# A change to a kernel

A Trainium2 kernel in raw Bass. Each change is traced through the code before it is run; then its result is given, and at the end why.

## The inputs

From the reference program:

~~~python
kernel_name = 'mk_gnn_resnorm_d2_gnn_r32_786f76'
~~~

The reference program's inputs, by name, type and shape:

~~~text
x: float32 [3125, 160]
src: int32 [103125]
dst: int32 [103125]
edge_attr_10: float32 [103125, 10]
edge_attr_4: float32 [103125, 4]
edge_attr_64: float32 [103125, 64]
node_vec1: float32 [3125, 1]
node_vec1_n2: float32 [3125, 1]
node_vec1_n3: float32 [3125, 1]
L0_gnn_lin1_ws: float32 [64, 64]
L0_gnn_lin1_wv: float32 [32, 32]
L0_gnn_fc_w1: float32 [64, 64]
L0_gnn_fc_w2: float32 [64, 224]
L0_gnn_sc_ws: float32 [64, 96]
L0_gnn_sc_wv: float32 [32, 32]
L0_gnn_lin2_ws: float32 [96, 96]
L0_gnn_lin2_wv: float32 [128, 32]
L1_gnn_Ws_sc_a: float32 [64, 64]
L1_gnn_Wv_sc_a: float32 [32, 32]
L1_gnn_Ws_sc_c: float32 [64, 64]
L1_gnn_Wv_sc_c: float32 [32, 32]
L1_gnn_Ws_l1_a: float32 [64, 64]
L1_gnn_Wv_l1_a: float32 [32, 32]
L1_gnn_Ws_l1_c: float32 [64, 64]
L1_gnn_Wv_l1_c: float32 [32, 32]
L1_gnn_W_fc1: float32 [10, 100]
L1_gnn_W_fc2: float32 [100, 192]
L1_gnn_Ws_l2_a: float32 [96, 96]
L1_gnn_Wv_l2_a: float32 [96, 96]
L1_gnn_Ws_l2_c: float32 [96, 96]
L1_gnn_Wv_l2_c: float32 [96, 96]
L1_gnn_Ws_l3: float32 [96, 64]
L1_gnn_Wv_l3: float32 [96, 32]
~~~

## The kernel

This version passes the check below. Parts that the changes do not touch are left out, as marked.

~~~python
import math
from contextlib import ExitStack
import concourse.bass as bass
from concourse import mybir
from concourse.alu_op_type import AluOpType as ALU
F32 = mybir.dt.float32
I32 = mybir.dt.int32
ACT = mybir.ActivationFunctionType
AX = mybir.AxisListType
P = 128
TILE = 128
GROUP = 2 * TILE
Q = 4
ITER = Q * GROUP
PAIR = 2 * GROUP
WIN = 32
NB = 5
S, V = 64, 32
D = S + 3 * V
EPS = 1e-5
INV_SQRT = lambda d: 1.0 / float(d) ** 0.5
class Layer:
    def __init__(self, vector_products, hidden, chunks):
        self.k = vector_products
        self.wn = 2 * S + V * self.k
        self.hidden = hidden
# ... lines 27 to 40 stand in the diff
    L0 = Layer(3, 64, [(S, P, slice(1, 4), 0), (S + P, P, slice(1, 4), 3), (S + 2 * P, 96, slice(0, 1), 6),
# ... lines 42 to 51 stand in the diff
        def sem(name):
            return ctx.enter_context(nc.semaphore(name))
        acc = sb("acc", [P, n_pad * U0])
        attr = sb("attr", [P, n_tiles, 4])
        rel = sb("rel", [P, n_pairs, 4])
        first = sb("first", [P, n_pairs], I32)
        flag = sb("flag", [P, 8], I32)
# ... lines 59 to 73 stand in the diff
        idx = sb("idx", [P, 2, 2 * Q], I32)
        prod = sb("prod", [P, Q, 2, L0.pn])
        rows = sb("rows", [P, Q, 2, D])
        hot = sb("hot", [P, 2, 4, WIN])
        whot = sb("whot", [P, 2, 4, WIN, 4])
        stage = sb("stage", [P, 2, U0 * P])
        xs = sb("xs", [S, NB, P])[:]
        xv = sb("xv", [96, NB, P])[:]
        xs_flat, xv_flat = (a.rearrange("p t n -> p (t n)") for a in (xs, xv))
# ... lines 83 to 90 stand in the diff
        tv = sb("tv", [96, NB, 2, P])[:]
        h_out = sb("h_out", [P, NB, D])[:]
        base = sb("base", [P, NB, D])[:]
        gates = sb("gates", [P, NB, 96])
        coef = sb("coef", [P, n_steps, 3, NB])
# ... lines 96 to 101 stand in the diff
        pre_ps = ps[:, 0:NB * 256].rearrange("p (t c) -> p t c", t=NB)
        turned = ps[:, 3 * 512:3 * 512 + NB * 3 * P].rearrange("p (t k c) -> p t k c", t=NB, k=3)
        LIN_BANKS = (7, 0, 1, 2, 7)
# ... lines 105 to 111 stand in the diff
        first_spread = sem("first_spread")
        setup_step = sem("setup_step")
        far_found = sem("far_found")
# ... lines 115 to 127 stand in the diff
        n1_lin, n1_lin_used, n1_stored = sem("n1_lin"), sem("n1_lin_used"), sem("n1_stored")
        n2_in, n2_staged, n2_tile, n2_scaled = sem("n2_in"), sem("n2_staged"), sem("n2_tile"), sem("n2_scaled")
        n2_summed, n2_out, n2_stored = sem("n2_summed"), sem("n2_out"), sem("n2_stored")
        var_ready = [sem("n1_var"), sem("n2_var")]
        std_ready = [sem("n1_std"), sem("n2_std")]
        chain = [sem("n1_chain"), sem("n2_chain")]
        passed = sem("passed")
        block = ctx.enter_context(nc.Block())
        def wait(eng, s, value):
            if not isinstance(value, int) or value > 0:
                eng.wait_ge(s, value)
        def hold(eng, s, value):
# ... lines 140 to 150 stand in the diff
            end = count - 1 if peel_last else count
            if end > first:
                with eng.Fori(first, end) as i:
                    body(i)
            if peel_last:
                body(count - 1)
        def spread(ap, axis, n):
            ap = ap.unsqueeze(axis)
# ... lines 159 to 201 stand in the diff
            (r1[96:128, R1S + 256:R1S + 384], comp[64:96, 0:128]),
            (r1[0:32, R1S + 384:R1S + 512], comp[64:96, 0:128]),
            (r1[0:64, R1W:R1W + 64], comp[0:64, 128:192]),
        ]
        for k in range(3):
# ... lines 207 to 213 stand in the diff
        first_f = setup[0:1, 3 * n_tiles:3 * n_tiles + n_pairs]
        o = 3 * n_tiles + n_pairs
        far_max = setup[:, o:o + 1]
        far_row = setup[0:1, o + 1:o + 2]
# ... lines 218 to 234 stand in the diff
            (r0[:, R0B:R0C].rearrange("p (k m c) -> p k m c", k=3, m=2)[:, :, 1], c0 * INV_SQRT(128)),
            (r0[:, R0C:R0D], c0 * INV_SQRT(128)), (r0[:, R0D:R0D + 96], c0 * INV_SQRT(96)),
# ... lines 237 to 243 stand in the diff
            ap = ap[bass.ds(j, 1)]
            return ap.rearrange("o p c -> (o p) c" if len(ap.shape) == 3 else "o p t c -> (o p) t c")
        def step_rows(dram):
            return dram.rearrange("(j t p) c -> j p t c", t=NB, p=P)
        def coef_of(table, j, m):
# ... lines 249 to 262 stand in the diff
            link(dve.tensor_reduce(stat[:, 0], z, AX.X, ALU.add))
            link(dve.tensor_scalar(stat[:, 1], stat[:, 0], 1.0 / D, None, ALU.mult))
            link(dve.tensor_tensor(z, z, spread(stat[:, 1], 2, D), ALU.subtract))
            link(dve.tensor_tensor(scratch, z, z, ALU.mult))
# ... lines 267 to 269 left out
        def deviation(act, l, j):
            act.wait_ge(var_ready[l], j + 1)
            act.activation(stat[:, 1], stat[:, 2], ACT.Sqrt, bias=eps[:], scale=1.0 / D).then_inc(std_ready[l], 1)
        class Link:
            def __init__(self, eng, s, start):
                self.eng, self.s, self.start, self.n = eng, s, start, 0
            def __call__(self, ins_):
                self.n += 1
                ins_.then_inc(self.s, 1)
                self.eng.wait_ge(self.s, self.start + self.n)
        class Edge:
            def __init__(self, n):
                self.loaded = sem(f"e{n}_loaded")
                self.mixed = sem(f"e{n}_mixed")
                self.hidden = sem(f"e{n}_hidden")
                self.weights = sem(f"e{n}_weights")
                self.index = [sem(f"e{n}_index{p}") for p in range(2)]
                self.rows = [sem(f"e{n}_rows{q}") for q in range(Q)]
                self.hot = sem(f"e{n}_hot")
                self.whot = sem(f"e{n}_whot")
                self.prod = sem(f"e{n}_prod")
# ... lines 291 to 295 left out
        def edge_loads(sp, l):
            e = edge[l]
            used = P if l == 0 else 10
            cols = ITER // 2 if l == 0 else ITER
            def nodes(i, par):
                sp.dma_start(idx[:, par], at(ins["src"], i)).then_inc(e.index[par], 16)
            def features(i):
                s = at(edge_feats[l], i)
                if l == 0:
                    sp.dma_start(edge_in[:, 0:512], s).then_inc(e.loaded, 16)
                else:
                    sp.dma_start(edge_in[0:10, 0:512], s[0]).then_inc(e.loaded, 16)
                    sp.dma_start(edge_in[32:42, 0:512], s[1]).then_inc(e.loaded, 16)
            def body(i, par):
                hold(sp, e.mixed, i)
                features(i)
                for q in range(Q):
                    hold(sp, e.rows[q], 32 * i)
                nodes(i + 1, par)
# ... lines 315 to 323 left out
        def edge_gathers(pool, l):
            e = edge[l]
            def body(i, par):
                hold(pool, e.index[par], 8 * i + 16 - 8 * par)
                for q in range(Q):
                    hold(pool, e.prod, i * Q + q - Q + 1)
                    for h in range(2):
                        pool.indirect_dma_start(
# ... lines 332 to 338 stand in the diff
            scale = INV_SQRT(64) if l == 0 else 1.0
            def body(i):
                act.wait_ge(e.mixed, i + 1)
                for q in range(Q):
                    wait(act, e.weights, (i - 1) * Q + q + 1)
                    act.activation(hidden[:, q * wide:(q + 1) * wide], hid_ps[:, q * wide:(q + 1) * wide], ACT.Silu,
                                   scale=scale).then_inc(e.hidden, 1)
# ... lines 346 to 349 left out
        def edge_tensor(pe, l, layer, general):
# ... lines 351 to 353 left out
            def mix(i):
                pe.wait_ge(e.loaded, loads * i + loads)
                wait(pe, e.hidden, Q * i)
                if l == 0:
                    pe.matmul(bank[0], w1_0[:], edge_in[:, 0:512], start=True, stop=True).then_inc(e.mixed, 1)
# ... lines 359 to 362 left out
            def radial(i, q):
                pe.wait_ge(e.hidden, i * Q + q + 1)
                wait(pe, e.prod, i * Q + q - 1)
                w = weights_of(q)
                for h in range(2):
                    if l == 0:
                        r = slice(64 * h, 64 * h + 64)
                        mm = pe.matmul(w[:, h, 0:layer.wn], hidden[r, q * P:(q + 1) * P], w2_0[r], start=True,
                                       stop=True)
                    else:
                        c = (2 * q + h) * P
                        mm = pe.matmul(w[:, h, 0:layer.wn], hidden[:, c:c + P], w2_1[:], start=True, stop=True)
                mm.then_inc(e.weights, 1)
            def sums(q, slot):
                o = bank[4 + slot][:, 0:WIN * layer.units].rearrange("p (n u) -> p n u", u=layer.units)
                for h in range(2):
                    t = 2 * (q % 2) + h
                    for m, (c, size, attrs, u) in enumerate(layer.chunks):
                        count = len(range(4)[attrs])
                        mm = pe.matmul(o[0:size, :, u:u + count], prod[:, q, h, c:c + size],
                                       whot[:, slot, t, :, attrs], start=(t == 0 and m == 0),
                                       stop=(t == 3 and m == len(layer.chunks) - 1), skip_group_check=True)
                mm.then_inc(e.agg, 1)
            def lagged(i, q):
# ... lines 387 to 390 left out
                if m % 2 == 0:
                    pe.wait_ge(e.whot, (i * Q + q - lag - m) // 2 + m // 2 + 1 if isinstance(i, int)
                               else i * 2 + (q - lag + 1) // 2 + 1)
                    w = (n // 2 - 1) if isinstance(i, int) else i * 2 + (q - lag) // 2 - 1
                    wait(pe, e.added, w)
                pe.wait_ge(e.prod, n + 1)
                sums(m, m // 2)
            def body(i, last=False):
                for q in range(Q):
                    radial(i, q)
                    if q == 1 and not last:
                        mix(i + 1)
                    if not general:
                        lagged(i, q)
                    elif q % 2 == 1:
                        w = i * 2 + q // 2
                        hold(pe, e.prod, i * Q + q + 1)
                        with pe.Fori(0, n_win) as v:
                            pe.wait_ge(e.whot, w * n_win + v + 1)
                            sums(q - 1, 0)
                            sums(q, 0)
# ... lines 412 to 418 left out
        def edge_vector(dve, l, layer, general):
            e = edge[l]
            U = layer.units
            def weighted_hot(w, slot, hot_slot, count, nodes):
# ... lines 423 to 425 left out
                dve.wait_ge(e.hot, count + 1)
                a = attr[:, 4 * w:4 * w + 4] if isinstance(w, int) else attr[:, bass.ds(w * 4, 4)]
                dve.tensor_tensor(whot[:, slot], spread(hot[:, hot_slot], 3, 4), spread(a, 2, WIN),
                                  ALU.mult).then_inc(e.whot, 1)
            def products(i, q):
                dve.wait_ge(e.rows[q], 32 * i + 32)
                dve.wait_ge(e.weights, i * Q + q + 1)
# ... lines 433 to 441 left out
                ins_.then_inc(e.prod, 1)
            def add(w, slot):
# ... lines 444 to 446 left out
                wait(dve, e.added, w)
                a = acc[:, bass.ds(offset, WIN * U)]
                dve.tensor_tensor(a, a, bank[4 + slot][:, 0:WIN * U], ALU.add).then_inc(e.added, 1)
            def body(i):
                for slot in range(2):
                    w = i * 2 + slot
                    if not general:
                        wait(dve, e.agg, i * Q + 2 * slot - 2)
                        weighted_hot(w, slot, slot, w, iota[:])
                        products(i, 2 * slot)
                        if not isinstance(i, int) or i > 0:
                            add(w - 2, slot)
                        products(i, 2 * slot + 1)
                        continue
                    products(i, 2 * slot)
                    products(i, 2 * slot + 1)
                    dve.tensor_copy(window[:], iota[:]).then_inc(e.window, 1)
                    hold(dve, e.window, w * (n_win + 1) + 1)
                    with dve.Fori(0, n_win) as v:
                        count = w * n_win + v
                        weighted_hot(w, 0, 0, count, window[:])
                        dve.wait_ge(e.agg, count * 2 + 2)
                        a = acc[:, bass.ds(v * (WIN * U), WIN * U)]
                        dve.tensor_tensor(a, a, bank[4][:, 0:WIN * U], ALU.add).then_inc(e.added, 1)
                        dve.wait_ge(e.added, count + 1)
                        dve.tensor_scalar(window[:], window[:], float(WIN), None, ALU.add).then_inc(e.window, 1)
                        dve.wait_ge(e.window, w * (n_win + 1) + v + 2)
            dve.memset(ps[:, 4 * 512:6 * 512], 0.0).then_inc(banks_cleared, 1)
            looped(dve, n_iter, body, first=2)
            if not general:
                for slot in range(2):
                    add(n_pairs - 2 + slot, slot)
                dve.wait_ge(e.added, n_pairs)
            dve.sem_inc(edges_done[l], 1)
# ... lines 481 to 508 stand in the diff
                sp.dma_start(xv_flat, at(ins["xv"], j)).then_inc(n1_in, 16)
            def load_rows1(j):
                sp.dma_start(x_rows, at(step_rows(ins["x_rows"]), j)).then_inc(n1_x_rows, 16)
            def store1(j):
                hold(sp, n1_lin_used, NB * j + NB)
                sp.dma_start(at(step_rows(h_dram[1]), j), h_out).then_inc(n1_stored, 16)
# ... lines 515 to 526 stand in the diff
            def load2(j):
                sp.dma_start(x_rows, at(step_rows(base_dram), j)).then_inc(n2_in, 16)
            def store2(j):
                hold(sp, n2_out, 2 * j + 2)
                sp.dma_start(at(step_rows(out), j), h_out).then_inc(n2_stored, 16)
            load2(0)
            with sp.Fori(1, n_steps) as j:
                hold(sp, n2_summed, j)
                load2(j)
                store2(j - 1)
            store2(n_steps - 1)
# ... lines 538 to 561 stand in the diff
            def turned_to_sbuf(j):
# ... lines 563 to 586 stand in the diff
            with eng.If(far_flag < 1):
                edges(eng, l, layer, False)
            with eng.Else():
                edges(eng, l, layer, True)
        @block.tensor
        def _(pe):
            pe.wait_ge(first_cast, 2)
            pe.matmul(first_bc, ones, first_f, start=True, stop=True).then_inc(first_spread, 1)
            pe.wait_ge(far_found, 1)
            pe.wait_ge(loaded, 16 * len(tables))
# ... lines 597 to 621 stand in the diff
                    pe.wait_ge(n1_staged, j * NB + t + 1)
                    pe.matmul(o[:, 0:96], xs[:, t], self0[0:S, 0:96], start=True, stop=False)
                    pe.matmul(o[:, 96:192], xv[:, t], self0[0:96, 96:192], start=False, stop=False,
                              skip_group_check=True)
                    for u in range(3):
                        pe.matmul(o[:, 96:192], unit(L0, t, u), r0[:, R0A + 96 * u:R0A + 96 * u + 96], start=False,
# ... lines 628 to 634 left out
                    pe.matmul(o[:, 0:96], unit(L0, t, 7)[0:S], r0[0:S, R0D:R0D + 96], start=False,
                              stop=True).then_inc(n1_tile, 1)
            def turn(j):
                pe.wait_ge(n1_x1, j + 1)
                for t in range(NB):
                    pe.transpose(turned[0:96, t, 1], zz_v[:, t, 0], ident[:])
                    pe.transpose(turned[0:96, t, 2], zz_v[:, t, 1], ident[:])
                    mm = pe.transpose(turned[:, t, 0], zz[:, t, 0:2 * S], ident[:])
                mm.then_inc(n1_turned, 1)
            def linears(j, scaled):
                pe.wait_ge(n1_copied, 2 * j + 2)
                for t in range(NB):
                    if t == 1:
                        pe.wait_ge(n1_scaled, scaled)
# ... lines 649 to 663 left out
                tile_sums(j, range(NB - 1, NB))
                linears(j - 1, j + 1)
            turn(n_steps - 1)
# ... lines 667 to 672 stand in the diff
                    pe.wait_ge(n2_staged, j * NB + t + 1)
                    o = bank[t][:, 0:2 * D].rearrange("p (m c) -> p m c", m=2)
                    for m, (u, k) in enumerate(((5, S), (0, P), (1, P), (4, 32))):
                        pe.matmul(o[:, :, 0:S], unit(L1, t, u)[0:k], r1[0:k, R1S + 128 * m:R1S + 128 * m + 128],
                                  start=(m == 0), stop=(m == 3))
                    pe.matmul(o[:, :, S:D], unit(L1, t, 3), r1[:, R1V:R1V + 192], start=True, stop=False)
                    for k in range(3):
                        mm = pe.matmul(o[:, :, S + V * k:S + V * k + V], unit(L1, t, k)[0:S], r1[0:S, R1W:R1W + 64],
                                       start=False, stop=(k == 2))
                    mm.then_inc(n2_tile, 1)
# ... lines 683 to 692 stand in the diff
            link(dve.tensor_copy(dst_f, dst_i))
            for m in range(2):
                dve.tensor_tensor(am[:, :, m], coef[:, :, m], coef[:, :, 2], ALU.mult)
            dve.wait_ge(first_spread, 1)
            link(dve.tensor_tensor(rel[:], dst_f.rearrange("p (w t) -> p w t", t=4), spread(first_bc, 2, 4),
# ... lines 698 to 703 left out
            link(dve.tensor_reduce(far_row, bank[6][0:1, 0:P], AX.X, ALU.max))
            link(dve.tensor_scalar(flag_f, far_row, (middle + 0.5) ** 2, None, ALU.is_gt))
            dve.tensor_copy(flag[0:1, 0:1], flag_f).then_inc(flag_ready, 1)
            dve.wait_ge(flag_spread, 1)
# ... lines 708 to 714 stand in the diff
            for tile, factor in signed:
# ... lines 716 to 735 stand in the diff
                dve.wait_ge(n1_tile, NB * j + NB)
                dve.tensor_tensor(pre, pre_ps[:, :, 0:192], spread(coef_of(coef, j, 0), 2, 192),
                                  ALU.mult).then_inc(n1_scaled, 1)
            def gated(j):
# ... lines 740 to 751 left out
                dve.tensor_tensor(zz_s, spread(z[:, :, 0:S], 2, 2), spread(ac, 3, S), ALU.mult)
                dve.tensor_tensor(zz_v, spread(z[:, :, S:D], 2, 2), spread(ac, 3, D - S), ALU.mult).then_inc(n1_x1, 1)
                assert link.n == LINKS1, link.n
            def collect(j):
                for t in range(NB):
                    dve.wait_ge(n1_lin, j * NB + t + 1)
                    o = bank[LIN_BANKS[t]]
                    dve.tensor_copy(h_out[:, t], o[:, 0:D])
                    dve.tensor_tensor(base[:, t], o[:, D:2 * D], z[:, t], ALU.add).then_inc(n1_lin_used, 1)
            scale(0)
            gated(0)
            with dve.Fori(1, n_steps) as j:
                scale(j)
                collect(j - 1)
                dve.wait_ge(n1_lin_used, NB * j)
# ... lines 767 to 773 stand in the diff
                dve.wait_ge(n2_tile, NB * j + NB)
                wait(dve, n2_out, 2 * j)
                o = ps[:, 0:NB * 512].rearrange("p (t c) -> p t c", t=NB)
                dve.tensor_tensor(z, o[:, :, 0:D], spread(coef_of(am, j, 0), 2, D), ALU.mult).then_inc(n2_scaled, 1)
                dve.tensor_tensor(scratch, o[:, :, D:2 * D], spread(coef_of(am, j, 1), 2, D),
                                  ALU.mult).then_inc(n2_scaled, 1)
# ... lines 780 to 785 left out
                wait(dve, n2_stored, 16 * j)
                dve.tensor_tensor(h_out[:, :, 0:S], z[:, :, 0:S], spread(stat[:, 0], 2, S),
                                  ALU.mult).then_inc(n2_out, 1)
                dve.tensor_tensor(h_out[:, :, S:D].rearrange("p t (c i) -> p t i c", i=3),
                                  z[:, :, S:D].rearrange("p t (i c) -> p t i c", i=3),
# ... lines 791 to 796 stand in the diff
    from concourse.bass_utils import run_bass_kernel_spmd
    x, src, dst = np.asarray(x), np.asarray(src), np.asarray(dst)
# ... lines 799 to 805 stand in the diff
        return np.pad(a, [(0, rows - a.shape[0])] + [(0, 0)] * (a.ndim - 1), **kw)
    def by_tile(a):
        return np.ascontiguousarray(np.moveaxis(a.reshape(-1, TILE, *a.shape[1:]), 0, 1))
    xp = pad(x, n_pad)
    x_rows = np.concatenate([xp[:, :S], xp[:, S:].reshape(n_pad, V, 3).transpose(0, 2, 1).reshape(n_pad, 3 * V)], 1)
    turned = x_rows.reshape(n_steps, NB * P, D).transpose(0, 2, 1)
    coef = np.concatenate([pad(a, n_pad) for a in (node_vec1, node_vec1_n2, node_vec1_n3)], 1)
    dst_p = pad(dst, e_pad, mode="edge")
    e64 = pad(edge_attr_64, e_pad).reshape(n_iter, Q, 2, TILE, 64)
    arrays = {
# ... lines 816 to 818 left out
        "src": pad(src, e_pad).reshape(n_iter, 2 * Q, TILE).transpose(0, 2, 1),
        "dst": by_tile(dst_p), "first": dst_p[::PAIR][None],
        "attr": by_tile(pad(edge_attr_4, e_pad)),
        "edge64": e64.transpose(0, 2, 4, 1, 3).reshape(n_iter, P, ITER // 2),
        "edge10": pad(edge_attr_10, e_pad).reshape(n_iter, 2, ITER // 2, 10).transpose(0, 1, 3, 2),
# ... lines 824 to 835 stand in the diff
           for k, a in arrays.items()}
    out = nc.dram_tensor("out", (n_pad, D), F32, kind="ExternalOutput").ap()
    gnn_kernel(nc, ins, out, n, e)
    r = run_bass_kernel_spmd(nc, [{f"in_{k}": a for k, a in arrays.items()}], core_ids=[0])
    return r.results[0]["out"][:n]
~~~

## The check

Each version is built for the chip and then run in the instruction-level simulator with its race detector on. The run must end, and the outputs must be finite and agree with the reference within bounds. A version can fail by a data race, a semaphore race, a deadlock, NaN or inf, wrong values, a read of memory that it has not written, or a refusal by the build. The simulator fills memory that was never written with NaN and refuses most reads of bytes that still belong to an earlier tile.

## Change 1, to the kernel above

~~~diff
--- before.py
+++ after.py
@@ -27,14 +27,41 @@
         self.pn = 2 * S + 3 * V * self.k
         self.chunks = chunks
         self.units = sum(len(range(4)[c[2]]) for c in chunks)
+R0A, R0B, R0C, R0D = 0, 3 * 96, 3 * 96 + 3 * 192, 4 * 96 + 3 * 192
+R0_COLS = R0D + 96
+R1S, R1V, R1W = 0, 4 * 128, 4 * 128 + 192
+R1_COLS = R1W + 64
+WEIGHTS = {
+    "lin0": 2 * 96,
+    "w1_0": P,
+    "w2_0": 2 * S + 3 * V,
+    "w1_1": P,
+    "w2_1": 2 * S + 2 * V,
+    "self0": 2 * 96,
+    "lin1s": 2 * S,
+    "lin1v": 4 * 96,
+    "r0": R0_COLS,
+    "l2t": 4 * 96,
+    "l3": 96,
+}
+def cross_parts():
+    parts = []
+    for k in range(3):
+        a, b = R0A + 96 * k, R0B + 192 * k + 96
+        for j, i, sign in (((k + 1) % 3, (k + 2) % 3, 1), ((k + 2) % 3, (k + 1) % 3, -1)):
+            row, col = ((64, a), (96, a), (0, b))[i]
+            parts.append((row, col + V * j, sign))
+    return parts
 def iterations(n_edges):
     return -(-n_edges // ITER) | 1
+def node_steps(n_nodes):
+    return -(-n_nodes // (NB * P)) | 1
 def gnn_kernel(nc, ins, out, n_nodes, n_edges):
     n_iter = iterations(n_edges)
     n_groups = n_iter * Q
     n_pairs = n_groups // 2
     n_tiles = 2 * n_groups
-    n_steps = -(-n_nodes // (NB * P))
+    n_steps = node_steps(n_nodes)
     n_pad = n_steps * NB * P
     n_win = -(-n_nodes // WIN)
     assert n_iter >= 4 and n_nodes + WIN - 1 <= n_pad
@@ -42,10 +69,6 @@
                        (0, S, slice(0, 1), 7)])
     L1 = Layer(2, 100, [(S, P, slice(1, 4), 0), (S + P, P, slice(0, 4, 3), 3), (0, S, slice(0, 1), 5)])
     U0, U1 = L0.units, L1.units
-    R0A, R0B, R0C, R0D = 0, 3 * 96, 3 * 96 + 3 * 192, 4 * 96 + 3 * 192
-    R0_COLS = R0D + 96
-    R1S, R1V, R1W = 0, 4 * 128, 4 * 128 + 192
-    R1_COLS = R1W + 64
     with ExitStack() as ctx:
         def sb(name, shape, dt=F32):
             return ctx.enter_context(nc.sbuf_tensor(name, shape, dt))
@@ -59,15 +82,15 @@
         iota = sb("iota", [P, WIN])
         window = sb("window", [P, WIN])
         ident = sb("ident", [P, P])
-        w1_0 = sb("w1_0", [P, P])
-        w2_0 = sb("w2_0", [P, L0.wn])
-        w1_1 = sb("w1_1", [P, P])
-        w2_1 = sb("w2_1", [P, L1.wn])
-        lin0 = sb("lin0", [P, 2 * 96])
-        self0 = sb("self0", [P, 2 * 96])
-        lin1s = sb("lin1s", [P, 2 * S])
-        lin1v = sb("lin1v", [P, 4 * 96])
-        r0 = sb("r0", [P, R0_COLS])
+        weights = sb("weights", [P, sum(WEIGHTS.values())])
+        w, o = {}, 0
+        for name, cols in WEIGHTS.items():
+            w[name] = weights[:, o:o + cols]
+            o += cols
+        lin0, w1_0, w2_0, w1_1, w2_1 = (w[name] for name in ("lin0", "w1_0", "w2_0", "w1_1", "w2_1"))
+        self0, lin1s, lin1v, r0 = (w[name] for name in ("self0", "lin1s", "lin1v", "r0"))
+        l2t, l3 = w["l2t"][0:96], w["l3"][0:96]
+        front = WEIGHTS["lin0"]
         r1 = sb("r1", [P, R1_COLS])
         edge_in = sb("edge_in", [P, ITER])
         hidden = sb("hidden", [P, ITER])
@@ -83,8 +106,9 @@
         x_rows = sb("x_rows", [P, NB, D])[:]
         pre = sb("pre", [P, NB, 192])[:]
         scratch = pre[:, :, 0:D]
-        z = sb("z", [P, NB, D])[:]
-        zz = sb("zz", [P, NB, 2 * D])[:]
+        z_all = sb("z", [P, NB * D])[:]
+        z = z_all.rearrange("p (t c) -> p t c", t=NB)
+        zz = prod[:].rearrange("p q h c -> p (q h c)")[:, 0:NB * 2 * D].rearrange("p (t c) -> p t c", t=NB)
         zz_s = zz[:, :, 0:2 * S].rearrange("p t (m c) -> p t m c", m=2)
         zz_v = zz[:, :, 2 * S:2 * D].rearrange("p t (m c) -> p t m c", m=2)
         ts = sb("ts", [P, NB, P])[:]
@@ -96,6 +120,7 @@
         am = sb("am", [P, n_steps, 2, NB])
         stat = sb("stat", [P, 3, NB])
         eps = sb("eps", [P, 1])
+        zero = sb("zero", [P, 1])
         ps = ctx.enter_context(nc.psum_tensor("ps", [P, 8 * 512], F32))
         bank = [ps[:, 512 * b:512 * b + 512] for b in range(8)]
         hid_ps = ps[:, 0:2 * 512]
@@ -105,7 +130,8 @@
         h_dram = [nc.dram_tensor(f"h{l}_rows", [n_pad, D], F32).ap() for l in range(2)]
         base_dram = nc.dram_tensor("base_rows", [n_pad, D], F32).ap()
         loaded = sem("loaded")
-        cleared = sem("cleared")
+        front_landed = sem("front_landed")
+        front_scaled = sem("front_scaled")
         weights_landed = sem("weights_landed")
         weights_scaled = sem("weights_scaled")
         first_cast = sem("first_cast")
@@ -115,13 +141,15 @@
         far_turned = sem("far_turned")
         flag_ready = sem("flag_ready")
         flag_spread = sem("flag_spread")
+        r1_cleared = sem("r1_cleared")
         comp_ready = sem("comp_ready")
         comp_scaled = sem("comp_scaled")
         comp_placed = sem("comp_placed")
         acc_zeroed = sem("acc_zeroed")
         banks_cleared = sem("banks_cleared")
         edges_done = [sem(f"edges_done{l}") for l in range(2)]
-        n0_in, n0_mm, n0_out, n0_stored = sem("n0_in"), sem("n0_mm"), sem("n0_out"), sem("n0_stored")
+        n0_in = [sem(f"n0_in{p}") for p in range(2)]
+        n0_mm, n0_out, n0_stored = sem("n0_mm"), sem("n0_out"), sem("n0_stored")
         n1_in, n1_x_rows, n1_staged, n1_tile = sem("n1_in"), sem("n1_x_rows"), sem("n1_staged"), sem("n1_tile")
         n1_scaled, n1_gates, n1_x1 = sem("n1_scaled"), sem("n1_gates"), sem("n1_x1")
         n1_turned, n1_copied = sem("n1_turned"), sem("n1_copied")
@@ -140,11 +168,12 @@
             if not isinstance(value, int) or value > 0:
                 eng.wait_ge(s, value)
                 eng.sem_inc(passed, 1)
-        def looped2(eng, body):
+        def looped2(eng, count, body):
             body(0, 0)
-            with eng.Fori(1, n_iter - 1, 2) as i:
-                body(i, 1)
-                body(i + 1, 0)
+            if count > 1:
+                with eng.Fori(1, count - 1, 2) as i:
+                    body(i, 1)
+                    body(i + 1, 0)
         def looped(eng, count, body, first=1, peel_last=False):
             for i in range(first):
                 body(i)
@@ -159,43 +188,8 @@
             shape = list(ap.shape)
             shape[axis] = n
             return ap.to_broadcast(shape)
-        fc1, fc2 = ins["L0_gnn_fc_w1"], ins["L0_gnn_fc_w2"]
-        placed = [(w1_0[0:64, 0:64], fc1), (w1_0[64:128, 64:128], fc1)]
-        for o, a, b in ((0, 0, 128), (128, 192, 224), (160, 160, 192), (192, 128, 160)):
-            placed += [(w2_0[p:p + 64, o:o + b - a], fc2[:, a:b]) for p in (0, 64)]
-        for o, a, b in ((0, 0, 128), (128, 160, 192), (160, 128, 160)):
-            placed.append((w2_1[0:100, o:o + b - a], ins["L1_gnn_W_fc2"][:, a:b]))
-        placed += [(w1_1[p:p + 10, 0:100], ins["L1_gnn_W_fc1"]) for p in (0, 32)]
-        lin2s, lin2v = ins["L0_gnn_lin2_ws"], ins["L0_gnn_lin2_wv"]
-        placed += [
-            (lin0[0:S, 0:S], ins["L0_gnn_lin1_ws"]), (self0[0:S, 0:96], ins["L0_gnn_sc_ws"]),
-            (r0[0:S, R0D:R0D + 96], lin2s[0:64]),
-        ]
-        for i in range(3):
-            placed += [
-                (lin0[V * i:V * i + V, 96 + V * i:96 + V * i + V], ins["L0_gnn_lin1_wv"]),
-                (self0[V * i:V * i + V, 96 + V * i:96 + V * i + V], ins["L0_gnn_sc_wv"]),
-            ]
-        for m, part in enumerate(("l1_a", "sc_a", "l1_c", "sc_c")):
-            r, c = S * (m // 2), S * (m % 2)
-            placed.append((lin1s[r:r + S, c:c + S], ins[f"L1_gnn_Ws_{part}"]))
-            for i in range(3):
-                placed.append((lin1v[V * i:V * i + V, m * 96 + V * i:m * 96 + V * i + V], ins[f"L1_gnn_Wv_{part}"]))
-        signs = []
-        for k in range(3):
-            a, b = R0A + 96 * k, R0B + 192 * k
-            placed.append((r0[0:64, a + V * k:a + V * k + V], lin2v[0:64]))
-            placed.append((r0[V + V * k:2 * V + V * k, b:b + 96], lin2s[64:96]))
-            placed.append((r0[V * k:V * k + V, R0C + V * k:R0C + V * k + V], lin2v[64:96]))
-            for j, i, sign in (((k + 1) % 3, (k + 2) % 3, 1), ((k + 2) % 3, (k + 1) % 3, -1)):
-                r, col = ((64, a), (96, a), (0, b + 96))[i]
-                part = r0[r:r + V, col + V * j:col + V * j + V]
-                placed.append((part, lin2v[96:128]))
-                signs.append((part, sign))
-        l2t, l3, comp = acc[0:96, 0:4 * 96], acc[0:96, 384:384 + 96], acc[0:96, 512:512 + 192]
-        for m, part in enumerate(("Ws_l2_a_t", "Ws_l2_c_t", "Wv_l2_a_t", "Wv_l2_c_t")):
-            placed.append((l2t[:, 96 * m:96 * m + 96], ins[part]))
-        placed += [(l3[:, 0:S], ins["L1_gnn_Ws_l3"]), (l3[:, S:96], ins["L1_gnn_Wv_l3"])]
+        signed = [(r0[r:r + V, c:c + V], sign * INV_SQRT(2)) for r, c, sign in cross_parts()]
+        comp = z_all[0:96, 0:192]
         comp_parts = [
             (r1[0:64, R1S:R1S + 128], comp[0:64, 0:128]),
             (r1[64:96, R1S + 128:R1S + 256], comp[64:96, 0:128]),
@@ -207,7 +201,7 @@
             for m in range(2):
                 col = R1V + 96 * m + V * k
                 comp_parts.append((r1[V + V * k:2 * V + V * k, col:col + V], comp[64:96, 128 + V * m:128 + V * m + V]))
-        setup = acc[:, 1024:]
+        setup = prod[:].rearrange("p q h c -> p (q h c)")
         dst_i = setup[:, 0:n_tiles].bitcast(I32)
         dst_f = setup[:, n_tiles:2 * n_tiles]
         far = setup[:, 2 * n_tiles:3 * n_tiles]
@@ -218,17 +212,14 @@
         flag_f = setup[0:1, o + 2:o + 3]
         flag_all = setup[:, o + 3:o + 4]
         ones = setup[0:1, o + 4:o + 4 + P]
-        SCRATCH = 1024 + o + 4 + P
-        assert n_pairs <= 512 and SCRATCH <= n_pad * U1
+        assert n_pairs <= 512 and o + 4 + P <= Q * 2 * L0.pn
         first_bc = bank[7][:, 0:n_pairs]
         tables = [(dst_i, ins["dst"]), (first[0:1, :], ins["first"]), (iota[:], ins["iota"]),
                   (ident[:], ins["ident"]), (attr[:], ins["attr"]), (coef[:], ins["coef"])]
-        clears = [w1_0[:], w1_1[:], w2_1[:], lin0[:], self0[:], lin1v[:], r0[:], r1[:]]
         c0 = INV_SQRT(64) * INV_SQRT(16)
         c1 = INV_SQRT(16)
         C_S, C_X = math.sin(math.pi / 8.0), math.cos(math.pi / 8.0)
         scaled = [
-            (lin0[0:S, 0:S], INV_SQRT(S)), (lin0[0:96, 96:192], INV_SQRT(V)),
             (self0[0:S, 0:96], INV_SQRT(S)), (self0[0:96, 96:192], INV_SQRT(V)),
             (r0[:, 0:R0B], c0 * INV_SQRT(128)),
             (r0[:, R0B:R0C].rearrange("p (k m c) -> p k m c", k=3, m=2)[:, :, 0], c0 * INV_SQRT(96) * INV_SQRT(3)),
@@ -237,7 +228,6 @@
             (lin1s[:, S:2 * S], C_S), (lin1v[0:96, 96:192], C_S),
             (lin1v[0:96, 288:384], C_S),
         ]
-        signed = [(part, sign * INV_SQRT(2)) for part, sign in signs]
         def at(ap, j):
             if isinstance(j, int):
                 return ap[j]
@@ -249,14 +239,19 @@
             if isinstance(j, int):
                 return table[:, j, m]
             return table[:, bass.ds(j, 1)].rearrange("p o m t -> p (o m) t")[:, m]
-        def stage_tiles(act, layer, staged, used, j, tiles=range(NB)):
+        x_slots = [(xs_flat, xv_flat), (ts[0:S].rearrange("p t n -> p (t n)"),
+                                        tv.rearrange("p t m n -> p (t m n)")[:, 0:NB * P])]
+        def stage_tiles(pool, layer, staged, used, j, clear):
             U = layer.units
-            for t in tiles:
+            for t in range(NB):
                 c = j * NB + t
-                wait(act, used, c if t == 0 else c - 1)
+                wait(pool, used, c if t == 0 else c - 1)
                 s = acc[:, c * (U * P):(c + 1) * (U * P)] if isinstance(c, int) else \
                     acc[:, bass.ds(c * (U * P), U * P)]
-                act.activation(stage[:, t % 2, 0:U * P], s, ACT.Copy).then_inc(staged, 1)
+                pool.tensor_copy(stage[:, t % 2, 0:U * P], s).then_inc(staged, 1)
+                if clear:
+                    pool.wait_ge(staged, c + 1)
+                    pool.tensor_copy(s, zero[:].to_broadcast([P, U * P])).then_inc(acc_zeroed, 1)
         def unit(layer, t, u):
             return stage[:, t % 2, 0:layer.units * P].rearrange("p (n u) -> p n u", u=layer.units)[:, :, u]
         def norm(dve, l, j, link):
@@ -332,7 +327,7 @@
                             out=rows[:, q, h], out_offset=None, in_=h_dram[l],
                             in_offset=bass.IndirectOffsetOnAxis(ap=idx[:, par, 2 * q + h:2 * q + h + 1], axis=0),
                         ).then_inc(e.rows[q], 16)
-            looped2(pool, body)
+            looped2(pool, n_iter, body)
         def edge_silu(act, l):
             e = edge[l]
             wide = P if l == 0 else GROUP
@@ -481,28 +476,28 @@
         LINKS1, LINKS2 = 9, 6
         @block.sync
         def _(sp):
-            for tile, s in tables:
+            for tile, s in tables[:3]:
                 sp.dma_start(tile, s).then_inc(loaded, 16)
-            sp.wait_ge(cleared, len(clears))
-            for tile, s in placed:
-                sp.dma_start(tile, s).then_inc(weights_landed, 16)
-            def load0(j):
-                sp.dma_start(xs_flat, at(ins["xs"], j)).then_inc(n0_in, 16)
-                sp.dma_start(xv_flat, at(ins["xv"], j)).then_inc(n0_in, 16)
+            sp.dma_start(weights[:, 0:front], ins["weights"][:, 0:front]).then_inc(front_landed, 16)
+            for tile, name in zip(x_slots[0], ("xs", "xv")):
+                sp.dma_start(tile, ins[name][0]).then_inc(n0_in[0], 16)
+            for tile, s in tables[3:]:
+                sp.dma_start(tile, s).then_inc(loaded, 16)
+            sp.dma_start(weights[:, front:], ins["weights"][:, front:]).then_inc(weights_landed, 16)
+            def load0(j, par):
+                for tile, name in zip(x_slots[par], ("xs", "xv")):
+                    sp.dma_start(tile, at(ins[name], j)).then_inc(n0_in[par], 16)
             def store0(j):
                 hold(sp, n0_out, j + 1)
                 sp.dma_start(at(step_rows(h_dram[0]), j), h_out).then_inc(n0_stored, 16)
-            def rows0(j):
-                hold(sp, n0_mm, j)
-                load0(j)
-                store0(j - 1)
-            load0(0)
-            with sp.Fori(1, n_steps) as j:
-                rows0(j)
+            def rows0(j, par):
+                hold(sp, n0_mm, j + 1)
+                load0(j + 2, par)
+                store0(j)
+            load0(1, 1)
+            looped2(sp, n_steps - 2, rows0)
+            store0(n_steps - 2)
             store0(n_steps - 1)
-            sp.wait_ge(comp_scaled, 3)
-            for tile, s in comp_parts:
-                sp.dma_start(tile, s).then_inc(comp_placed, 16)
             edge_loads(sp, 0)
             def load1(j):
                 sp.dma_start(xs_flat, at(ins["xs"], j)).then_inc(n1_in, 16)
@@ -515,12 +510,17 @@
                 sp.dma_start(at(step_rows(base_dram), j), base).then_inc(n1_stored, 16)
             load1(0)
             load_rows1(0)
-            with sp.Fori(1, n_steps) as j:
-                hold(sp, n1_tile, NB * j)
-                load1(j)
-                hold(sp, n1_x1, j)
-                load_rows1(j)
+            hold(sp, n1_tile, NB)
+            load1(1)
+            hold(sp, n1_x1, 1)
+            load_rows1(1)
+            with sp.Fori(1, n_steps - 1) as j:
+                hold(sp, n1_tile, NB * j + NB)
+                load1(j + 1)
                 store1(j - 1)
+                hold(sp, n1_x1, j + 1)
+                load_rows1(j + 1)
+            store1(n_steps - 2)
             store1(n_steps - 1)
             edge_loads(sp, 1)
             sp.wait_ge(n1_stored, 32 * n_steps)
@@ -538,24 +538,24 @@
             sp.wait_ge(n2_stored, 16 * n_steps)
         @block.gpsimd
         def _(pool):
-            pool.memset(acc[:, SCRATCH:], 0.0).then_inc(acc_zeroed, 1)
+            pool.memset(zero[:], 0.0).then_inc(acc_zeroed, 1)
+            pool.memset(acc[:], 0.0).then_inc(acc_zeroed, 1)
             pool.wait_ge(n0_stored, 16 * n_steps)
             edge_gathers(pool, 0)
-            cols = n_pad * U1
-            a = 0
-            for t in range(n_steps):
-                b = min((t + 1) * NB * P * U0, cols)
-                pool.wait_ge(n1_staged, NB * (t + 1))
-                if a < b:
-                    pool.memset(acc[:, a:b], 0.0).then_inc(acc_zeroed, 1)
-                a = max(a, b)
+            pool.wait_ge(edges_done[0], 1)
+            pool.wait_ge(acc_zeroed, 2)
+            looped(pool, n_steps, lambda j: stage_tiles(pool, L0, n1_staged, n1_tile, j, True))
             pool.wait_ge(n1_stored, 32 * n_steps)
             edge_gathers(pool, 1)
-        zero_parts = len([t for t in range(n_steps) if t * NB * P * U0 < n_pad * U1])
+            pool.wait_ge(edges_done[1], 1)
+            looped(pool, n_steps, lambda j: stage_tiles(pool, L1, n2_staged, n2_tile, j, False))
         @block.scalar
         def _(act):
+            act.wait_ge(r1_cleared, 1)
+            act.wait_ge(comp_scaled, 3)
+            for tile, s in comp_parts:
+                act.dma_start(tile, s).then_inc(comp_placed, 16)
             edge_silu(act, 0)
-            act.wait_ge(edges_done[0], 1)
             def gate(j):
                 act.wait_ge(n1_scaled, j + 1)
                 act.activation(gates[:], pre[:, :, 0:96], ACT.Sigmoid).then_inc(n1_gates, 1)
@@ -563,24 +563,15 @@
                 act.wait_ge(n1_turned, j + 1)
                 act.activation(ts, turned[:, :, 0], ACT.Copy).then_inc(n1_copied, 1)
                 act.activation(tv, turned[0:96, :, 1:3], ACT.Copy).then_inc(n1_copied, 1)
-            stage_tiles(act, L0, n1_staged, n1_tile, 0)
             gate(0)
             with act.Fori(1, n_steps) as j:
-                stage_tiles(act, L0, n1_staged, n1_tile, j, range(2))
                 deviation(act, 0, j - 1)
-                stage_tiles(act, L0, n1_staged, n1_tile, j, range(2, NB))
                 turned_to_sbuf(j - 1)
                 gate(j)
             deviation(act, 0, n_steps - 1)
             turned_to_sbuf(n_steps - 1)
             edge_silu(act, 1)
-            act.wait_ge(edges_done[1], 1)
-            stage_tiles(act, L1, n2_staged, n2_tile, 0)
-            with act.Fori(1, n_steps) as j:
-                stage_tiles(act, L1, n2_staged, n2_tile, j, range(2))
-                deviation(act, 1, j - 1)
-                stage_tiles(act, L1, n2_staged, n2_tile, j, range(2, NB))
-            deviation(act, 1, n_steps - 1)
+            looped(act, n_steps, lambda j: deviation(act, 1, j))
         def branched(eng, edges, l, layer):
             eng.wait_ge(flag_ready, 1)
             far_flag = eng.value_load(flag[0:1, 0:1], min_val=0, max_val=1)
@@ -597,25 +588,26 @@
             pe.matmul(bank[6][0:1, 0:P], far_max, ident[:], start=True, stop=True).then_inc(far_turned, 1)
             pe.wait_ge(flag_ready, 1)
             pe.matmul(bank[5][:, 0:1], ones, flag_f, start=True, stop=True).then_inc(flag_spread, 1)
-            pe.wait_ge(weights_landed, 16 * len(placed))
-            for m in range(4):
-                a, b = ((0, S), (0, S), (S, 96), (S, 96))[m]
-                c = (0, 64, 128, 160)[m]
-                mm = pe.matmul(bank[4][0:96, c:c + b - a], l2t[:, 96 * m:96 * m + 96], l3[:, a:b], start=True,
+            pe.wait_ge(front_scaled, 2)
+            def rows0(j, par):
+                pe.wait_ge(n0_in[par], 16 * j + 32 - 16 * par)
+                wait(pe, n0_out, j)
+                s, v = (a.rearrange("p (t n) -> p t n", t=NB) for a in x_slots[par])
+                for t in range(NB):
+                    pe.matmul(pre_ps[:, t, 0:S], s[:, t], lin0[0:S, 0:S], start=True, stop=True)
+                    mm = pe.matmul(pre_ps[:, t, S:D], v[:, t], lin0[0:96, 96:192], start=True, stop=True)
+                mm.then_inc(n0_mm, 1)
+            looped2(pe, n_steps, rows0)
+            pe.wait_ge(weights_landed, 16)
+            for m, (a, b, c) in enumerate(((0, S, 0), (0, S, 64), (S, 96, 128), (S, 96, 160))):
+                mm = pe.matmul(bank[7][0:96, c:c + b - a], l2t[:, 96 * m:96 * m + 96], l3[:, a:b], start=True,
                                stop=True)
             mm.then_inc(comp_ready, 1)
-            pe.wait_ge(weights_scaled, len(scaled) + len(signed))
-            def rows0(j):
-                pe.wait_ge(n0_in, 32 * j + 32)
-                wait(pe, n0_out, j)
-                for t in range(NB):
-                    pe.matmul(pre_ps[:, t, 0:S], xs[:, t], lin0[0:S, 0:S], start=True, stop=True)
-                    mm = pe.matmul(pre_ps[:, t, S:D], xv[:, t], lin0[0:96, 96:192], start=True, stop=True)
-                mm.then_inc(n0_mm, 1)
-            looped(pe, n_steps, rows0)
             pe.wait_ge(n0_out, n_steps)
+            pe.wait_ge(comp_scaled, 3)
             branched(pe, edge_tensor, 0, L0)
             pe.wait_ge(edges_done[0], 1)
+            pe.wait_ge(weights_scaled, len(scaled) + len(signed))
             def tile_sums(j, tiles):
                 for t in tiles:
                     o = pre_ps[:, t]
@@ -667,6 +659,7 @@
             linears(n_steps - 1, n_steps)
             branched(pe, edge_tensor, 1, L1)
             pe.wait_ge(edges_done[1], 1)
+            pe.wait_ge(comp_placed, 16 * len(comp_parts))
             def rows2(j):
                 wait(pe, n2_scaled, 2 * j)
                 for t in range(NB):
@@ -683,10 +676,13 @@
             looped(pe, n_steps, rows2)
         @block.vector
         def _(dve):
-            for tile in clears:
-                dve.memset(tile, 0.0).then_inc(cleared, 1)
+            dve.memset(r1[:], 0.0).then_inc(r1_cleared, 1)
             dve.memset(eps[:], EPS).then_inc(setup_step, 1)
             dve.memset(ones, 1.0).then_inc(first_cast, 1)
+            dve.wait_ge(front_landed, 16)
+            dve.tensor_scalar(lin0[0:S, 0:S], lin0[0:S, 0:S], INV_SQRT(S), None, ALU.mult).then_inc(front_scaled, 1)
+            dve.tensor_scalar(lin0[0:96, 96:192], lin0[0:96, 96:192], INV_SQRT(V), None,
+                              ALU.mult).then_inc(front_scaled, 1)
             dve.wait_ge(loaded, 16 * len(tables))
             link = Link(dve, setup_step, 1)
             dve.tensor_copy(first_f, first[0:1, :]).then_inc(first_cast, 1)
@@ -708,7 +704,13 @@
             link(dve.tensor_copy(flag_all, bank[5][:, 0:1]))
             link(dve.scalar_tensor_tensor(out=rel[:], in0=spread(first_bc, 2, 4), scalar=flag_all,
                                           in1=rel[:], op0=ALU.mult, op1=ALU.add))
-            dve.wait_ge(weights_landed, 16 * len(placed))
+            def rows0(j):
+                dve.wait_ge(n0_mm, j + 1)
+                wait(dve, n0_stored, 16 * j)
+                dve.tensor_tensor(h_out, pre_ps[:, :, 0:D], spread(coef_of(coef, j, 0), 2, D),
+                                  ALU.mult).then_inc(n0_out, 1)
+            looped(dve, n_steps, rows0)
+            dve.wait_ge(weights_landed, 16)
             for tile, factor in scaled:
                 dve.tensor_scalar(tile, tile, factor, None, ALU.mult).then_inc(weights_scaled, 1)
             dve.wait_ge(weights_scaled, len(scaled))
@@ -716,20 +718,11 @@
                 dve.tensor_scalar(tile, tile, factor, None, ALU.mult).then_inc(weights_scaled, 1)
             dve.wait_ge(comp_ready, 1)
             g = c1 * C_X
-            dve.tensor_scalar(comp[0:64, :], bank[4][0:64, 0:192], g, None, ALU.mult).then_inc(comp_scaled, 1)
-            dve.tensor_scalar(comp[64:96, 0:128], bank[4][64:96, 0:128], g * INV_SQRT(3), None,
+            dve.tensor_scalar(comp[0:64, :], bank[7][0:64, 0:192], g, None, ALU.mult).then_inc(comp_scaled, 1)
+            dve.tensor_scalar(comp[64:96, 0:128], bank[7][64:96, 0:128], g * INV_SQRT(3), None,
                               ALU.mult).then_inc(comp_scaled, 1)
-            dve.tensor_scalar(comp[64:96, 128:192], bank[4][64:96, 128:192], g, None,
+            dve.tensor_scalar(comp[64:96, 128:192], bank[7][64:96, 128:192], g, None,
                               ALU.mult).then_inc(comp_scaled, 1)
-            def rows0(j):
-                dve.wait_ge(n0_mm, j + 1)
-                wait(dve, n0_stored, 16 * j)
-                dve.tensor_tensor(h_out, pre_ps[:, :, 0:D], spread(coef_of(coef, j, 0), 2, D),
-                                  ALU.mult).then_inc(n0_out, 1)
-            looped(dve, n_steps, rows0)
-            dve.wait_ge(n0_stored, 16 * n_steps)
-            dve.wait_ge(comp_placed, 16 * len(comp_parts))
-            dve.memset(acc[:, 0:SCRATCH], 0.0).then_inc(acc_zeroed, 1)
             dve.wait_ge(acc_zeroed, 2)
             branched(dve, edge_vector, 0, L0)
             def scale(j):
@@ -767,7 +760,7 @@
                 gated(j)
                 dve.wait_ge(n1_stored, 32 * j)
             collect(n_steps - 1)
-            dve.wait_ge(acc_zeroed, 2 + zero_parts)
+            dve.wait_ge(acc_zeroed, 2 + NB * n_steps)
             branched(dve, edge_vector, 1, L1)
             def rows2(j):
                 link = Link(dve, chain[1], j * LINKS2)
@@ -791,6 +784,42 @@
                                   spread(spread(stat[:, 0], 2, 3), 3, V), ALU.mult).then_inc(n2_out, 1)
                 assert link.n == LINKS2, link.n
             looped(dve, n_steps, rows2)
+def placed_weights(given):
+    import numpy as np
+    tiles = {name: np.zeros((P, cols), np.float32) for name, cols in WEIGHTS.items()}
+    def put(name, row, col, block):
+        tiles[name][row:row + block.shape[0], col:col + block.shape[1]] = block
+    g0 = {name[len("L0_gnn_"):]: np.asarray(a) for name, a in given.items() if name.startswith("L0_gnn_")}
+    g1 = {name[len("L1_gnn_"):]: np.asarray(a) for name, a in given.items() if name.startswith("L1_gnn_")}
+    for h in range(2):
+        put("w1_0", S * h, S * h, g0["fc_w1"])
+        put("w1_1", 32 * h, 0, g1["W_fc1"])
+        for col, a, b in ((0, 0, 128), (128, 192, 224), (160, 160, 192), (192, 128, 160)):
+            put("w2_0", S * h, col, g0["fc_w2"][:, a:b])
+    for col, a, b in ((0, 0, 128), (128, 160, 192), (160, 128, 160)):
+        put("w2_1", 0, col, g1["W_fc2"][:, a:b])
+    put("lin0", 0, 0, g0["lin1_ws"])
+    put("self0", 0, 0, g0["sc_ws"])
+    for i in range(3):
+        put("lin0", V * i, 96 + V * i, g0["lin1_wv"])
+        put("self0", V * i, 96 + V * i, g0["sc_wv"])
+    for m, part in enumerate(("l1_a", "sc_a", "l1_c", "sc_c")):
+        put("lin1s", S * (m // 2), S * (m % 2), g1[f"Ws_{part}"])
+        for i in range(3):
+            put("lin1v", V * i, 96 * m + V * i, g1[f"Wv_{part}"])
+    lin2s, lin2v = g0["lin2_ws"], g0["lin2_wv"]
+    put("r0", 0, R0D, lin2s[0:64])
+    for k in range(3):
+        put("r0", 0, R0A + 96 * k + V * k, lin2v[0:64])
+        put("r0", V + V * k, R0B + 192 * k, lin2s[64:96])
+        put("r0", V * k, R0C + V * k, lin2v[64:96])
+    for row, col, _ in cross_parts():
+        put("r0", row, col, lin2v[96:128])
+    for m, part in enumerate(("Ws_l2_a", "Ws_l2_c", "Wv_l2_a", "Wv_l2_c")):
+        put("l2t", 0, 96 * m, g1[part].T)
+    put("l3", 0, 0, g1["Ws_l3"])
+    put("l3", 0, S, g1["Wv_l3"])
+    return np.concatenate(list(tiles.values()), 1)
 def kernel(x, src, dst, edge_attr_10, edge_attr_4, edge_attr_64, node_vec1, node_vec1_n2, node_vec1_n3, **weights):
     import numpy as np
     import concourse.bacc as bacc
@@ -799,7 +828,7 @@
     n, e = x.shape[0], src.shape[0]
     n_iter = iterations(e)
     e_pad = n_iter * ITER
-    n_steps = -(-n // (NB * P))
+    n_steps = node_steps(n)
     n_pad = n_steps * NB * P
     def pad(a, rows, **kw):
         a = np.asarray(a)
@@ -824,12 +853,7 @@
         "iota": np.tile(np.arange(WIN, dtype=np.float32), (P, 1)),
         "ident": np.eye(P, dtype=np.float32),
     }
-    for name, w in weights.items():
-        w = np.asarray(w)
-        if name[-6:] in ("s_l2_a", "s_l2_c", "v_l2_a", "v_l2_c"):
-            arrays[name[-7:] + "_t"] = w.T
-        else:
-            arrays[name] = w
+    arrays["weights"] = placed_weights(weights)
     nc = bacc.Bacc("TRN2", target_bir_lowering=False, num_devices=1)
     arrays = {k: np.ascontiguousarray(a) for k, a in arrays.items()}
     ins = {k: nc.dram_tensor(f"in_{k}", a.shape, mybir.dt.from_np(a.dtype), kind="ExternalInput").ap()
~~~

### Trace

1. Hunks in order.
- Layout constants, `WEIGHTS`, `cross_parts`, `node_steps` (odd step count) move to module level.
- Weight tiles become slices of one `weights` tile. `zz` becomes a view of `prod`, and `z` becomes `z_all`. `zero` is new.
- Semaphores: `front_landed`, `front_scaled`, `r1_cleared` and two `n0_in` are new; `cleared` goes.
- `looped2` takes a count. The `placed` list is removed. `comp` moves from `acc` to `z_all[0:96, 0:192]`, and `setup` from `acc` to `prod`.
- `stage_tiles` moves from ScalarE to GpSimd and clears `acc` as it goes.
- SP: `load0` has two slots, `load1` is prefetched one step further, the `comp_parts` DMAs leave.
- GpSimd: whole `acc` memset, staging for both layers. ScalarE: issues the `comp_parts` DMAs, keeps the deviations.
- PE: `rows0` runs early, the composed product goes to bank 7, waits move. DVE: `rows0` runs earlier, waits on `n0_stored` and `comp_placed` go.
- Host: `placed_weights` builds one array.

2. Does the host array match the old placement? `cross_parts` gives `((64, a), (96, a), (0, b))[i]` with `b = R0B + 192 * k + 96`, which equals the old `(0, b + 96)`. `l2t` holds `.T` of the same four weights. `w2_0` is 224 columns and `w2_1` is 192, equal to `wn` of 2·64+32·3 and 2·64+32·2. `np.zeros` supplies the zeros that the clears gave, and both sides iterate `WEIGHTS` in one order, so columns agree.

3. Front weights: SP loads `weights[:, 0:front]`. DVE waits `front_landed` 16 and scales two disjoint blocks; PE waits `front_scaled` 2. The rest has `weights_landed` 16, awaited by PE and DVE. `l2t`, `l3`, `w1` and `w2` are absent from the printed `scaled` entries, so PE may use them after landing. `self0`, `r0` and `lin1*` are covered by `pe.wait_ge(weights_scaled, ...)` after layer 0's edges.

4. Do the two input slots of `rows0` agree? Step 0 waits `n0_in[0]` 32; step 1 waits `n0_in[1]` 16+32-16=32; step 2 waits `n0_in[0]` 64. Two DMAs of 16 feed each step. `load0(j + 2, par)` follows `hold(sp, n0_mm, j + 1)`, so the slot is free. With n_steps=5, `looped2(sp, 3, ...)` runs j=0, then 1 and 2, loading steps 2, 3 and 4 and storing 0, 1, 2; steps 3 and 4 are stored after. The counts close.

5. Slot 1 lies in `ts` and `tv`. ScalarE next writes them after `n1_turned`, which PE increments long after its slot reads. `load1(0)` refills `xs` after `store0(n_steps - 1)` held on `n0_out`, itself after the last `n0_mm`. Ordered.

6. The removed `dve.wait_ge(n0_stored, 16 * n_steps)`: could `collect(0)` overwrite `h_out` under the last layer-0 store? GpSimd waits that full value before its gathers, the gathers increment `e.rows[q]`, and `products` waits for them. The order reaches DVE through that chain.

7. `prod` now holds `setup`. DVE's `products` overwrite `ones`, `flag_f` and `far_max`; PE's reads end at `flag_spread`, which DVE awaits. Size: `prod` has 4·2·(128+288)=3328 columns and `zz` takes 5·320=1600. Before `zz` is written in layer 0, DVE's final `add` has awaited the window sums that read `prod`. Before layer 1's products, `collect(n_steps - 1)` waits `n1_lin`, after PE's transposes. No conflict appears.

8. Bank 7: `first_bc` is read by DVE before its `rows0`. PE waits on `n0_out` during its own `rows0` before writing the composed product there. Edges start after `pe.wait_ge(comp_scaled, 3)`, so the bank is evacuated. After PE's `rows0`, `comp_ready` needs only `weights_landed` on PE, and DVE waits for `comp_ready` after its own `rows0`, so there is no cycle between PE and DVE.

9. GpSimd staging: `pool.tensor_copy` reads SBUF `acc` after `edges_done`. Slots for t=0..4 are 0,1,0,1,0. At t=0 it waits for c completed tiles, otherwise c-1; t=0 of step 1 waits 5, so the slot-0 tile 4 is done, and t=1 waits 5, covering tile 3. The clear waits `staged` c+1 before writing `s`. `zero` is awaited by `acc_zeroed` 2, and DVE waits 2+5·n_steps before layer 1. No operand lies in PSUM. The work is partition-local, so each core stays on its own partitions.

10. SP's layer-1 prefetch: iteration j=1 holds `n1_tile` 10, loads step 2, stores step 0 after `n1_lin_used` 5, then holds `n1_x1` 2. DVE's step 1 runs `scale(1)`, `collect(0)`, `gated(1)`, then waits `n1_stored` 32, which that store supplies. At j=n_steps-1 DVE waits for the store of n_steps-2, issued after the loop. No deadlock.

11. Now `comp` inside `z_all`. DVE writes it and increments `comp_scaled` to 3. ScalarE waits 3 and `r1_cleared`, then issues `act.dma_start(tile, s).then_inc(comp_placed, 16)` with sources in `comp`. Who waits for those reads to finish before `z` is rewritten? The removed `dve.wait_ge(comp_placed, 16 * len(comp_parts))` did this for the old place. The one printed wait is now `pe.wait_ge(comp_placed, 16 * len(comp_parts))`, just before `rows2`, after `edges_done[1]`.

12. When is `z` next written? In the layer-0 node phase: `gated(j)` uses `z[:, :, 0:S]` and `norm` performs `link(dve.tensor_tensor(z, z, ..., ALU.subtract))`. `comp` covers partitions 0-95, columns 0-191: all 160 columns of tile 0 and 32 of tile 1. So `gated(0)` overwrites the DMA sources.

13. Does another chain close it? ScalarE continues to `edge_silu(act, 0)` right after issuing, and its `e.hidden` increments order only the issue, not the transfer. The Trainium skill's DMA page gives completion only through the full semaphore count, and says that completions are not FIFO per issuing engine. SP's and GpSimd's DMAs carry other semaphores. Lines 740-751 of `gated` are left out, and no printed line there waits for `comp_placed`. So the DMA reads of `comp` and DVE's first write of `z` are unordered. In time a whole edge layer lies between them, so the values would probably be right.

14. The destination `r1` is fine: memset before `r1_cleared`, and PE reads only after the full `comp_placed`. Layer 1's `z` write in `rows2` follows `n2_tile`, hence that wait.

15. Weighing: weights, loops, staging and PSUM close. The open place is the write-after-read on `z_all[0:96, 0:192]` between ScalarE-issued DMAs and `gated(0)`. It would be met as a data race if the detector judges by ordering rather than by overlap in time. The forecast is a data race.

Verdict before the run: it fails with a data race (chance of passing: 25 in 100).

### Result

The version failed with a data race.

~~~text
RaceCondition: Single-core race (core 0)
WRITE(z) without proper synchronization with prior op READ(z) that updates comp_placed to 64, but this WRITE only waited on comp_placed >= 0. The prior op is SDMA packets on HWDGE queue of Activation (qActDynamicHW) engines 0,1,2,3,4,5,6,7,8,9,10,11,12,13,14,15 (#3 on engine 0).
Prior Instruction I-776 : ACT DMACopy out=[dt.float32@r1_set+384:[[768, 32], [1, 128]]] in=[dt.float32@z_set+51200:[[800, 32], [1, 128]]] queue=qActDynamicHW mode=Copy oob_is_err=True cce_op=AluOpType.bypass single_packet=False ant_dge_precooked=False  update:S[comp_placed]+=16
Current Instruction I-3160 : DVE TensorTensor wait:S[n1_gates]>=1 out=[dt.float32@z_set:[[800, 128], [160, 5], [1, 64]]] in=[dt.float32@pre_set:[[960, 128], [192, 5], [1, 64]], dt.float32@gates_set:[[480, 128], [96, 5], [1, 64]]] op=AluOpType.mult  update:S[n1_chain]++1
~~~

## Trying a fix

Steps 11 to 13 found it. I-776 is the fourth `comp_parts` copy, whose source `comp[64:96, 0:128]` gives `z_set+51200` and raises `comp_placed` to 64. I-3160 is DVE's write of `z` in `gated(0)`. DVE needs the full count before that write.

~~~diff
--- before.py
+++ after.py
@@ -753,4 +753,5 @@
                     dve.tensor_tensor(base[:, t], o[:, D:2 * D], z[:, t], ALU.add).then_inc(n1_lin_used, 1)
             scale(0)
+            dve.wait_ge(comp_placed, 16 * len(comp_parts))
             gated(0)
             with dve.Fori(1, n_steps) as j:
~~~

The new wait takes the full count of all `comp_parts` copies, so every read of `comp` has ended before DVE first writes `z`. ScalarE issues them after `r1_cleared` and `comp_scaled`, both raised by DVE long before, so no cycle arises. PE's wait on the same total is unaffected. The remaining risk is a second fault in the moved staging, the `prod` views or the prefetch that this race hid; the trace found those ordered. Chance of passing: 84 in 100.

The patched version passed the check.

The pass confirms that DVE's full-count wait closes the reported race and that it hid no second fault that this check finds; it was not run on a chip. The patch cures the fault. The wait stands after `scale(0)`, which writes only `pre`, and just before `gated(0)`, so `scale(0)` is not held by it. Placing I-3160 in `gated(0)` rests on left-out lines.

## Why change 1 failed

The rule, from the message and the Trainium skill's DMA page: of a DMA's own completion count only the full one shows that its bytes are settled, so a compute engine that overwrites its source is safe once it is ordered after that count, by its own wait or through a chain of semaphores. In the passing kernel DVE's own wait on `comp_placed` protected the old `comp` in `acc` before DVE's memset.

On a chip nothing orders the pair either, but a whole edge layer lies between. Harm needs a DMA delayed past it (not run).

The trace in hindsight. The forecast of the failing run was right, and by the real cause. Steps 11 to 13 decided it.

The patched version passed with step 9's waits as the change wrote them, so the check found nothing against that step. Recounted: 3328 and 1600 columns in step 7, waits of 32, 32 and 64 in step 4, 10, 5 and 32 in step 10, and 160 plus 32 columns in step 12 all hold.

Step 7's claim that DVE's final `add` awaited the window sums rests on left-out lines. Step 12 quoted the subtraction in `norm`; the message names a product with `gates`, likely an earlier write in the left-out lines of `gated`. The result settles step 13's doubt about an unseen wait (there is none) and step 15's about whether the detector judges by ordering (it does).

To carry over. When a DMA source buffer is moved onto another tile's bytes, or a completion wait is removed or moved to another engine, find the first later write of those bytes on each compute engine and check that it is ordered after the DMA's full count, directly or through a chain of semaphores.
